# A change to a kernel

A Trainium2 kernel in raw Bass. Each change is traced through the code before it is run; then its result is given, and at the end why.

## The inputs

From the reference program:

~~~python
kernel_name = 'mk_gnn_ffn_d2_gnn_r16_5592f5'
~~~

The reference program's inputs, by name, type and shape:

~~~text
x: float32 [3125, 256]
src: int32 [103125]
dst: int32 [103125]
L0_gnn_W: float32 [4, 64, 256]
L0_gnn_att: float32 [4, 128]
L0_ffn_sW1: float32 [256, 256]
L0_ffn_sb1: float32 [256]
L0_ffn_sW2: float32 [256, 128]
L0_ffn_sb2: float32 [128]
L0_ffn_sW3: float32 [128, 256]
L0_ffn_sb3: float32 [256]
L0_ffn_eW1: float32 [4, 256, 128]
L0_ffn_eb1: float32 [4, 128]
L0_ffn_eW2: float32 [4, 128, 64]
L0_ffn_eb2: float32 [4, 64]
L0_ffn_eW3: float32 [4, 64, 256]
L0_ffn_eb3: float32 [4, 256]
L0_ffn_gW: float32 [256, 4]
L0_ffn_gb: float32 [4]
L1_gnn_W1: float32 [256, 256]
L1_gnn_b1: float32 [256]
L1_gnn_W2: float32 [256, 256]
L1_gnn_b2: float32 [256]
L1_gnn_a: float32 [1]
L1_ffn_attention_mask: float32 [8, 1, 1, 256]
L1_ffn_wr: float32 [256, 1]
L1_ffn_br: float32 [1]
L1_ffn_w1: float32 [256, 1024]
L1_ffn_b1: float32 [1024]
L1_ffn_w2: float32 [1024, 256]
L1_ffn_b2: float32 [256]
~~~

## The kernel

This version passes the check below. Parts that the changes do not touch are left out, as marked.

~~~python
import concourse.bass as bass
from concourse import mybir
from contextlib import ExitStack, contextmanager
FP32 = mybir.dt.float32
BF16 = mybir.dt.bfloat16
FP32R = mybir.dt.float32r
I32 = mybir.dt.int32
ALU = mybir.AluOpType
ACT = mybir.ActivationFunctionType
AXX = mybir.AxisListType.X
N = 3125
P = 125
T = N // P
U = 5
F = 256
KF = F // 128
HEADS = 4
DH = F // HEADS
# ... lines 19 to 38 left out
D1 = DH + 1
# ... lines 40 to 51 left out
CSPLIT = ((0, 112), (112, P))
# ... lines 53 to 75 stand in the diff
    v.drain()
    for u in range(U):
        v.bn_aggr(out=mv[:, u, :], in_=st[:, u, :])
    v.drain()
    v.tensor_copy(MV[:, bass.ds(i * U, U), :], mv[:, :, :])
    v.drain()
# ... lines 82 to 84 left out
def normalize_batch(v, X, H, MV, rstd, i, hready, t_ready, dve, first):
    for u in range(U):
# ... lines 87 to 89 left out
        v.tensor_scalar(H[:, u, :], X[:, bass.ds(t, 1), :].rearrange("p a f -> p (a f)"),
                        MV[:, bass.ds(t, 1), 0:1].rearrange("p a b -> p (a b)"),
                        rstd[:, bass.ds(t, 1)], ALU.subtract, ALU.mult).then_inc(hready, 1)
def setup_phase(k):
    nc = k.nc
    with scope(nc) as (sb, pb, sem):
# ... lines 96 to 98 left out
            def _(pool):
                g = nc.gpsimd
                g.memset(k.ident[:, :], 0.0)
                g.memset(k.ones[:, :], 1.0)
                g.iota(iota_int[:, :], pattern=[[1, P]], base=0, channel_multiplier=0)
                g.drain()
                g.affine_select(out=k.ident[:, :], in_=k.ident[:, :], compare_op=ALU.not_equal, fill=1.0,
                                base=0, pattern=[[-1, 128]], channel_multiplier=1)
                g.tensor_copy(k.iota_row[:, :], iota_int[:, :])
                g.drain()
                g.tensor_copy(k.ident_bf[:, :], k.ident[:, :])
                g.drain()
def transpose_batch(pe, t_, k, H, ps_t, h_ready, ht_ready, t_ready, i, first):
    for b, tiles in enumerate(BANKS):
# ... lines 113 to 120 left out
def edges_and_projection_phase(k):
    nc = k.nc
    v, a, t_, g = nc.vector, nc.scalar, nc.tensor, nc.gpsimd
# ... lines 124 to 130 stand in the diff
        w_rows = sb("w_rows", [128, KF, F], FP32)
# ... lines 132 to 134 left out
        st = sb("bn_st", [P, U, 6], FP32)
        mv = sb("bn_mv", [P, T, 2], FP32)
        std = sb("std", [P, T], FP32)
        rstd = sb("rstd", [P, T], FP32)
        eps = sb("eps", [P, 1], FP32)
# ... lines 140 to 523 left out
# ... lines 524 to 530 stand in the diff
# ... lines 531 to 546 left out
# ... lines 547 to 552 stand in the diff
                    v.tensor_copy(iota_rep[:, gg, :, :], k.iota_row[:, :].unsqueeze(2).to_broadcast([128, P, 2]))
                v.drain()
                top_b = k.top[:, :].unsqueeze(1).to_broadcast([P, T, HEADS])
# ... lines 556 to 567 left out
                def scale(t):
                    dve.wait_ge(first_done, t + 1)
                    v.tensor_tensor(out=full[:, :, :, :], in0=zs[:, bass.ds(t, 1), :].rearrange("p a (h c) -> p (a h) c", h=HEADS).unsqueeze(2)
                                    .to_broadcast([P, HEADS, 2, D1]),
                                    in1=src_exp[:, bass.ds(t, 1), :, :].rearrange("p a h e -> p (a h) e").unsqueeze(3)
                                    .to_broadcast([P, HEADS, 2, D1]), op=ALU.mult).then_inc(scaled, 1)
# ... lines 574 to 582 left out
                def hots(i, first):
                    for u in range(U):
# ... lines 585 to 594 left out
                        for cut, hot in ((k.rowG, row_hot), (k.colG, col_hot)):
                            v.tensor_tensor(out=hot[:, u, :, :, :], in0=iota_rep[:, :, :, :],
                                            in1=cut[:, bass.ds(i * U + u, 1), :, :].rearrange("q a g c -> q (a g) c").unsqueeze(2)
                                            .to_broadcast([128, U, P, 2]), op=ALU.is_equal).then_inc(hot_done, 1)
# ... lines 599 to 726 left out
            def _(pool):
                g.iota(low_i[:, :], pattern=[[P, U]], base=0, channel_multiplier=1)
                g.drain()
                g.tensor_copy(low[:, :], low_i[:, :])
                g.drain().then_inc(consts, 1)
                pool.wait_ge(seg_ready, 1)
                for j in range(U):
                    g.indirect_dma_start(out=win[:, j, :], out_offset=None, in_=k.key_win,
                                         in_offset=bass.IndirectOffsetOnAxis(ap=seg_i[:, j:j + 1], axis=0)).then_inc(k.more_in, 16)
            @block.vector
            def _(dve):
                dve.wait_ge(consts, 1)
                v.tensor_scalar(k.base[:, :], k.base[:, :], float(NSEG), None, ALU.add)
                v.drain()
                v.tensor_scalar(seg_i[:, :], k.base[:, :], float(SROWS - 1), None, ALU.min)
                v.drain().then_inc(seg_ready, 1)
                dve.wait_ge(k.more_in, 16 * U * r)
                cut_keys(nc, v, low, win, rel, rq_i, rq_f, rq, lo)
                v.nop().then_inc(cut_ready, 1)
                dve.wait_ge(cut_psum, 1)
                copy_cut(v, k.rowG, ps_q)
                copy_cut(v, k.colG, ps_l)
                v.drain()
            @block.tensor
            def _(pe):
                pe.wait_ge(cut_ready, 1)
                transpose_cuts(t_, k, rq, lo, ps_q, ps_l).then_inc(cut_psum, 1)
# ... lines 754 to 764 left out
            def _(dve):
                nc.vector.memset(zero[:, :], 0.0)
                nc.vector.drain().then_inc(zero_set, 1)
            @block.sync
            def _(sp):
                sp.wait_ge(k.ed_first, 32)
                sp.wait_ge(k.blk_stored, 32 * U + 32)
                store_last_block(k, sp)
                sp.wait_ge(k.blk_stored, 32 * U + 64)
                sp.wait_ge(zero_set, 1)
                with sp.Fori(0, T) as t:
                    sp.dma_start(k.counts_low[bass.ds(t * P, P), :], zero[:, :]).then_inc(cleared, 16)
                sp.wait_ge(cleared, 16 * T)
# ... lines 778 to 793 left out
            def _(sp):
                sp.sem_inc(stored, 32)
                with sp.Fori(0, T) as i:
                    sp.wait_ge(stored, 32 * (i + 1))
                    sp.dma_start(high[:, :, :], tile(k.counts, i)).then_inc(in_done, 16)
                    sp.dma_start(low[:, :, :], tile(k.counts_low, i)).then_inc(in_done, 16)
                    sp.wait_ge(sum_done, i + 1)
                    sp.dma_start(tile(k.counts, i), high[:, :, :]).then_inc(stored, 16)
                    sp.dma_start(tile(k.counts_low, i), low[:, :, :]).then_inc(stored, 16)
                sp.wait_ge(stored, 32 * (T + 1))
# ... lines 804 to 830 left out
            def _(pe):
                with pe.Fori(0, T) as i:
                    for u in range(U):
                        pe.wait_ge(hot_done, U * i + u + 1)
                        for b, groups in enumerate(HB):
                            for s, gg in enumerate(groups):
                                for c in range(2):
                                    last = t_.matmul(ps[0:P, b, s * P:(s + 1) * P], col_hot[:, gg, :, c], row_hot[:, gg, :, c],
                                                     start=(c == 0), stop=(c == 1))
                        last.then_inc(hist_done, 1)
def transpose_counts_phase(k, name, counts, countsT, with_max):
    nc = k.nc
    v, t_ = nc.vector, nc.tensor
    with scope(nc) as (sb, pb, sem):
# ... lines 845 to 847 left out
        junk = sb(name + "junk", [P, N], BF16)
# ... lines 849 to 855 left out
            def _(sp):
                sp.sem_inc(stored, 16)
                if with_max:
                    for h in range(HEADS):
                        sp.dma_start(es_row[:, h, :].rearrange("q (t p) -> q t p", p=P),
                                     k.es_dram[:, h, :].unsqueeze(0).to_broadcast([P, T, P])).then_inc(es_loaded, 16)
                with sp.Fori(0, T) as i:
                    sp.wait_ge(stored, 16 * (i + 1))
                    sp.dma_start(tile[:, :, :], counts.rearrange("(t p) d -> p t d", p=P)[:, :, bass.ds(i * P, P)]).then_inc(tile_in, 16)
                    sp.wait_ge(tr_done, i + 1)
                    sp.dma_start(countsT[bass.ds(i * P, P), :], tr[:, :]).then_inc(stored, 16)
                sp.wait_ge(stored, 16 * (T + 1))
            @block.tensor
            def _(pe):
                with pe.Fori(0, T) as i:
                    pe.wait_ge(tile_in, 16 * (i + 1))
                    for t in range(T):
                        last = t_.matmul(ps[0:P, t // TQ, (t % TQ) * P:(t % TQ + 1) * P], tile[:, t, :], k.ident_bf[0:P, 0:P],
                                         start=True, stop=True)
                    last.then_inc(tr_psum, 1)
# ... lines 876 to 899 left out
def gat_attend_phase(k, name, planes):
# ... lines 901 to 906 left out
    with scope(nc) as (sb, pb, sem):
# ... lines 908 to 928 left out
        with nc.Block() as block:
            @block.sync
            def _(sp):
                sp.wait_ge(rowsT_ready, 1)
                for j in range(2):
                    sp.dma_start(k.rows_dram[j].rearrange("h t p -> (h t) p"), rowsT[:, j, :]).then_inc(rows_stored, 16)
                sp.wait_ge(rows_stored, 32)
                with sp.Fori(0, HEADS) as h:
                    sp.wait_ge(exp_done, 2 * TT * h + 2)
                    for j in range(2):
                        sp.dma_start(row_b[:, bass.ds(h % 2, 1), j, :].rearrange("p a n -> p (a n)"),
                                     k.rows_dram[j, bass.ds(h, 1)].rearrange("a t p -> a (t p)").to_broadcast([P, N])).then_inc(row_in, 16)
                    for t in range(TT):
                        sp.wait_ge(pv_done, TT * h + t + 1 - last_use(t, RC, TT) + TT)
                        sp.dma_start(cnt[:, t % RC, :], planes[t // T][(t % T) * P:(t % T + 1) * P, :]).then_inc(cz_in[t % RC], 16)
                        sp.dma_start(zt[:, t % RC, :], k.z_dram[t % T, :, bass.ds(h, 1), :].rearrange("p a c -> p (a c)")).then_inc(cz_in[t % RC], 16)
# ... lines 945 to 981 left out
            def _(act):
# ... lines 983 to 990 left out
                def head_sums(h):
# ... lines 992 to 997 left out
                def head(h, first):
# ... lines 999 to 1005 left out
                    for t in range(TT):
# ... lines 1007 to 1010 left out
                        a.activation(e1[:, t % R1, :], row_b[:, bass.ds(h % 2, 1), 0, :].rearrange("p a n -> p (a n)"), ACT.Exp,
                                     bias=es_now[:, 0, t % T:t % T + 1]).then_inc(exp_done, 1)
                        act.wait_ge(e2_free, TT * h + t + 1 - last_use(t, R2, TT) + TT)
                        act.sem_inc(act_passed, 1)
                        a.activation(e2[:, t % R2, :], row_b[:, bass.ds(h % 2, 1), 1, :].rearrange("p a n -> p (a n)"), ACT.Exp,
                                     bias=es_now[:, 1, t % T:t % T + 1]).then_inc(exp_done, 1)
# ... lines 1017 to 1053 left out
def gat_finish_phase(k):
    nc = k.nc
    v = nc.vector
    with scope(nc) as (sb, pb, sem):
        den = sb("den", [P, HEADS, T], FP32)
        st = sb("fin_bn_st", [P, U, 6], FP32)
        mv = sb("fin_bn_mv", [P, U, 2], FP32)
        x_in = sem("x_in_again")
        with nc.Block() as block:
            @block.sync
            def _(sp):
                sp.dma_start(k.X[:, :, :], k.x.rearrange("(t p) f -> p t f", p=P)).then_inc(x_in, 16)
            @block.vector
            def _(dve):
# ... lines 1068 to 1076 left out
                for h in range(HEADS):
                    v.tensor_tensor(out=k.X[:, :, h * DH:(h + 1) * DH], in0=k.X[:, :, h * DH:(h + 1) * DH],
# ... lines 1079 to 1086 stand in the diff
    NM = len(GROUPS)
# ... lines 1088 to 1091 left out
    WHOLE = 2
# ... lines 1093 to 1105 stand in the diff
        ps = pb("ps_sets", [128, 8, 512], FP32)
# ... lines 1107 to 1112 left out
        def data(b):
            return (b + U - 1) % U
        def slots(m):
# ... lines 1116 to 1121 stand in the diff
                sp.sem_inc(bank_free, 2 * U)
# ... lines 1123 to 1127 left out
                def load_cnt(j, m):
                    t0, n = GROUPS[m]
                    for lo_, hi_ in SPLIT:
                        sp.dma_start(cnt[lo_:hi_, t0:t0 + n, :],
                                     k.counts.rearrange("(t p) d -> p t d", p=P)[lo_:hi_, t0:t0 + n, bass.ds(j * QB, QB)]).then_inc(cnt_in[m], 16)
# ... lines 1133 to 1150 left out
            def _(act):
                def scaled(b, h, some):
                    q = HEADS * b + h
                    for u in some:
# ... lines 1155 to 1159 left out
                        a.activation(slope[:, u, :], ps[0:P, BANK[h % 2][u], W3:2 * W3], ACT.Copy,
                                     scale=k.dst_exp[:, bass.ds(U * data(b) + u, 1), h, 1:2].rearrange("p a e -> p (a e)")).then_inc(slope_done, 1)
                def masks(b, h, m, part, first):
# ... lines 1163 to 1177 left out
                    for s in range(*part):
                        a.activation(kinds[:, slots(m)[0] + s, 0, :], ed_b[:, h, :], ACT.Relu, scale=MASK_SCALE,
                                     bias=k.es_mask[:, t0 + s, h:h + 1]).then_inc(mask_done, 1)
# ... lines 1181 to 1197 left out
            def _(dve):
                def make_kinds(b, h, m):
# ... lines 1200 to 1210 left out
                    v.tensor_tensor(out=kinds[:, lo:hi, 1, :], in0=cnt[:, t0:t0 + n, :], in1=kinds[:, lo:hi, 0, :],
                                    op=ALU.subtract).then_inc(kinds_done, n)
# ... lines 1213 to 1219 left out
                def add_parts(h):
                    v.tensor_tensor(out=num[:, h, :, :], in0=both[:, :, 0:D1], in1=both[:, :, D1:2 * D1], op=ALU.add)
# ... lines 1222 to 1238 stand in the diff
                        for m in range(NM):
                            if before:
# ... lines 1241 to 1244 left out
                                if m == 3:
                                    v.drain()
# ... lines 1247 to 1255 stand in the diff
                v.tensor_scalar(minus[:, :, :, :], zparts(k)[:, W0:W0 + WN, :, 1, :, :].rearrange("p t h c d -> p t h (c d)"), -1.0, None, ALU.mult)
# ... lines 1257 to 1259 left out
                with dve.Fori(1, U) as b:
                    block_kinds(b, False)
# ... lines 1262 to 1270 stand in the diff
                for j in range(U):
# ... lines 1272 to 1297 left out
def column(ap):
    return ap.rearrange("(p a) -> p a", a=1)
def moe_phase(k):
    nc = k.nc
    v, a, t_ = nc.vector, nc.scalar, nc.tensor
    X, wr = k.X, k.args
# ... lines 1304 to 1311 stand in the diff
        mv = sb("bn_mv_m", [P, U, 2], FP32)
        MV = k.MV
        std = sb("std_m", [P, T], FP32)
        rstd = sb("rstd_m", [P, T], FP32)
        eps = sb("eps_m", [P, 1], FP32)
        warm = sb("warm_m", [P, 1], FP32)
        w1 = sb("moe_w1", [128, KF, NB1, 128], FP32)
# ... lines 1319 to 1323 left out
        b1 = sb("moe_b1", [128, NB1], FP32)
        b2p = sb("moe_b2p", [128, PAIRS], FP32)
        b2s = sb("moe_b2s", [128, 1], FP32)
        gw = sb("gate_w", [128, KF, EX], FP32)
        gb = sb("gate_b", [EX, 1], FP32)
# ... lines 1329 to 1347 left out
        top = sb("m_top_bits", [P, U, F], FP32)
        half = sb("m_half", [P, U], FP32)
        root_i = sb("m_root_i", [P, U], I32)
# ... lines 1351 to 1356 stand in the diff
        f_done, f_out, share_psum, share_out = sem("m_f_done"), sem("m_f_out"), sem("m_share_psum"), sem("m_share_out")
# ... lines 1358 to 1360 left out
        with nc.Block() as block:
            @block.sync
            def _(sp):
                sp.dma_start(gw[:, :, :], wr["L0_ffn_gW"].rearrange("(q i) e -> i q e", i=128)).then_inc(first_in, 16)
                w1e = wr["L0_ffn_eW1"].rearrange("e (q i) o -> q i e o", i=128)
                w1s = wr["L0_ffn_sW1"].rearrange("(q i) (b o) -> q i b o", i=128, o=128)
# ... lines 1367 to 1373 stand in the diff
                sp.dma_start(b3[0:EX, :], wr["L0_ffn_eb3"]).then_inc(w_in, 16)
                sp.dma_start(b3[EX:EX + 1, :], wr["L0_ffn_sb3"].rearrange("(a f) -> a f", a=1)).then_inc(w_in, 16)
# ... lines 1376 to 1380 left out
                for e in range(EX):
                    sp.dma_start(w2p[:, e, (e % 2) * H2:(e % 2 + 1) * H2], wr["L0_ffn_eW2"][e]).then_inc(w_in, 16)
# ... lines 1383 to 1396 stand in the diff
                                pattern=[[128, PAIRS], [1, 128]], channel_multiplier=-H2)
                g.drain()
# ... lines 1399 to 1404 stand in the diff
                v.drain().then_inc(stats_done, 1)
                v.memset(w2p[:, :, :], 0.0)
                v.drain().then_inc(cleared, 1)
                v.memset(k.pa[:, :, 2 * F:X2].bitcast(FP32), 1.0)
                v.memset(g5[:, :, :], 1.0)
# ... lines 1410 to 1416 stand in the diff
# ... lines 1417 to 1460 left out
                def gated(i):
                    for c in range(PAIRS):
                        for j, (lo, n) in enumerate(HALVES):
                            dve.wait_ge(f_out, FO * i + 2 + 2 * (1 + NB1 + c) + j + 1)
                            dve.wait_ge(share_psum, 2 * PAIRS * i + 2 * c + j + 1)
                            v.tensor_tensor(out=A2p[:, c, lo:lo + n], in0=ps_f[:, j, 0:n], in1=A2p[:, c, lo:lo + n], op=ALU.mult)
                            v.drain().then_inc(share_out, 1)
                def combine(i):
                    for b, tiles in enumerate(BANKS):
                        n = len(tiles)
                        dve.wait_ge(o_done, 3 * i + b + 1)
# ... lines 1472 to 1478 stand in the diff
                    v.drain()
# ... lines 1480 to 1483 left out
                    for _ in range(4):
                        v.scalar_tensor_tensor(out=square[:, :], in0=root[:, :], scalar=-0.5, in1=root[:, :], op0=ALU.mult, op1=ALU.mult)
                        v.drain()
                        v.tensor_tensor(out=square[:, :], in0=square[:, :], in1=half[:, :], op=ALU.mult)
# ... lines 1488 to 1500 stand in the diff
                    v.drain().then_inc(top_split, 1)
                    v.tensor_tensor(out=k.pa[:, bass.ds(i * U, U), 0:F], in0=line[:, :, :], in1=top[:, :, :], op=ALU.subtract)
                    v.drain()
                normalize_batch(v, X, H, MV, rstd, 0, h_ready, t_ready, dve, True)
                normalize_batch(v, X, H, MV, rstd, 1, h_ready, t_ready, dve, False)
                gates(0)
# ... lines 1507 to 1513 stand in the diff
                    gated(i - 1)
# ... lines 1515 to 1521 stand in the diff
                combine(U - 1)
                batch_stats(v, X, st, mv, MV, U - 1)
            @block.scalar
# ... lines 1525 to 1531 stand in the diff
                        act.wait_ge(t_ready, 3 * i + b + 1)
# ... lines 1533 to 1539 stand in the diff
                        a.activation(lgT[:, lo:lo + n], ps_f[0:EX, m % 2, 0:n], ACT.Identity, bias=gb[:, 0:1]).then_inc(f_out, 1)
                        m += 1
                    for o in range(NB1):
                        for lo, n in HALVES:
# ... lines 1544 to 1555 stand in the diff
                    a.drain().then_inc(gt_ready, 1)
                    for c in range(PAIRS):
                        for lo, n in HALVES:
                            act.wait_ge(f_done, FO * i + m + 1)
                            a.activation(A2p[:, c, lo:lo + n], ps_f[:, m % 2, 0:n], ACT.Relu, bias=b2p[:, c:c + 1]).then_inc(f_out, 1)
                            m += 1
                    for lo, n in HALVES:
# ... lines 1563 to 1584 stand in the diff
# ... lines 1585 to 1593 left out
                def layers(i, first=False):
# ... lines 1595 to 1598 left out
                    for lo, n in HALVES:
                        free(m)
                        for q in range(KF):
                            last = t_.matmul(ps_f[0:EX, m % 2, 0:n], gw[:, q, :], HT[:, q, lo:lo + n], start=(q == 0), stop=(q == KF - 1))
# ... lines 1603 to 1608 stand in the diff
                                last = t_.matmul(ps_f[:, m % 2, 0:n], w1[:, q, o, :], HT[:, q, lo:lo + n], start=(q == 0), stop=(q == KF - 1))
# ... lines 1610 to 1615 left out
                    if first:
                        pe.wait_ge(w_in, 16 * (5 + EX))
# ... lines 1618 to 1621 left out
                    for c in range(PAIRS):
                        for j, (lo, n) in enumerate(HALVES):
                            if c == 0:
                                free(m)
                            else:
                                pe.wait_ge(share_out, 2 * (PAIRS * i + c - 1) + j + 1)
# ... lines 1628 to 1638 left out
                    for j, (lo, n) in enumerate(HALVES):
                        pe.wait_ge(share_out, 2 * (PAIRS * (i + 1) - 1) + j + 1)
# ... lines 1641 to 1644 left out
                def outputs(i, first):
                    pe.wait_ge(f_out, FO * (i + 1) + 2)
                    pe.wait_ge(share_out, 2 * PAIRS * (i + 1))
                    for b, tiles in enumerate(BANKS):
                        if not first:
                            pe.wait_ge(o_out, 3 * (i - 1) + b + 1)
                        for s, u in enumerate(tiles):
# ... lines 1652 to 1654 left out
                            for c in range(PAIRS):
                                t_.matmul(dst, A2p[:, c, cols], w3p[:, c, :], start=False, stop=False)
# ... lines 1657 to 1663 stand in the diff
                with pe.Fori(2, U) as i:
                    layers(i - 1)
# ... lines 1666 to 1672 left out
    tiles = slice(i * U, (i + 1) * U)
# ... lines 1674 to 1694 left out
def search_tables(v, k, nib):
# ... lines 1696 to 1702 left out
# ... lines 1703 to 1709 stand in the diff
    NS = U * len(counts)
    TB = NS * U
# ... lines 1712 to 1718 stand in the diff
# ... lines 1719 to 1721 left out
# ... lines 1722 to 1728 stand in the diff
        num = sb(name + "num", [P, T], FP32)
        one = sb(name + "one", [P, T], FP32)
# ... lines 1731 to 1734 left out
        bias = sb(name + "bias", [P, 2, F], FP32)
        slope = sb(name + "slope", [P, 1], FP32)
        st = sb(name + "bn_st", [P, U, 6], FP32)
        mv = sb(name + "bn_mv", [P, U, 2], FP32)
# ... lines 1739 to 1751 left out
        with nc.Block() as block:
            @block.sync
            def _(sp):
# ... lines 1755 to 1767 left out
                w1, b1 = k.args["L1_ffn_w1"], k.args["L1_ffn_b1"]
                sp.dma_start(k.ffn_w1[:, :, :], w1.rearrange("(q i) o -> i q o", i=128)).then_inc(next_in, 16)
                for o in range(HIDDEN // 128):
                    sp.dma_start(k.ffn_b1[:, o:o + 1], column(b1[o * 128:(o + 1) * 128])).then_inc(next_in, 16)
                sp.wait_ge(next_in, 16 * (1 + HIDDEN // 128))
            @block.gpsimd
            def _(pool):
                for j in range(2):
                    pool.dma_start(W[:, j, :, :], k.args[f"L1_gnn_W{j + 1}"].rearrange("(q i) o -> i q o", i=128)).then_inc(w_in, 16)
                    pool.dma_start(bias[:, j, :], k.args[f"L1_gnn_b{j + 1}"].unsqueeze(0).to_broadcast([P, F])).then_inc(b_in, 16)
                pool.dma_start(slope[:, :], k.args["L1_gnn_a"].unsqueeze(0).to_broadcast([P, 1])).then_inc(b_in, 16)
                pool.dma_start(k.wr_b[:, :], k.args["L1_ffn_wr"].rearrange("f a -> a f").to_broadcast([P, F])).then_inc(router_in, 16)
                pool.dma_start(k.br_b[:, :], k.args["L1_ffn_br"].unsqueeze(0).to_broadcast([P, 1])).then_inc(router_in, 16)
# ... lines 1781 to 1789 left out
# ... lines 1790 to 1795 stand in the diff
# ... lines 1796 to 2042 left out
def ffn_phase(k):
    nc = k.nc
    v, a, t_ = nc.vector, nc.scalar, nc.tensor
    X, wr = k.X, k.args
    HB8 = HIDDEN // 128
    NT = (TOPK + P - 1) // P
# ... lines 2049 to 2069 left out
    with scope(nc) as (sb, pb, sem):
        H = sb("f_h", [P, NT, F], FP32)
        xg = sb("f_rows_in", [P, NT, XR], FP32)
        HT = sb("f_hT", [128, 2, KF, QB], FP32)
        w1, b1 = k.ffn_w1, k.ffn_b1
        w2 = sb("f_w2", [128, HB8, F], FP32)
        b2 = sb("f_b2", [P, F], FP32)
        A = sb("f_a", [128, HB8, QB], FP32)
# ... lines 2078 to 2084 stand in the diff
        found = sb("f_found", [P, NR], FP32)
# ... lines 2086 to 2117 left out
        with nc.Block() as block:
            @block.sync
            def _(sp):
                sp.dma_start(b2[:, :], wr["L1_ffn_b2"].unsqueeze(0).to_broadcast([P, F])).then_inc(b_in, 16)
                for lo_, hi_ in SPLIT:
                    sp.dma_start(rows_of_block(k.x_dram, L)[lo_:hi_, :, 0:F], X[lo_:hi_, L * U:T, :]).then_inc(x_stored, 16)
                sp.dma_start(w2[:, :, :], wr["L1_ffn_w2"].rearrange("(q i) o -> i q o", i=128)).then_inc(w_in, 16)
                sp.wait_ge(wt_done, 1)
                sp.dma_start(rows_of_block(k.x_dram, L)[:, :, F:XR], k.stat[:, L * U:T, :]).then_inc(x_stored, 16)
                sp.wait_ge(rest_done, 1)
                for lo_, hi_ in SPLIT:
                    sp.dma_start(k.out.rearrange("(t p) f -> p t f", p=P)[lo_:hi_, (L - 1) * U:T, :], rest[lo_:hi_, :, :]).then_inc(rest_stored, 16)
                sp.wait_ge(x_stored, 48)
                sp.wait_ge(rest_stored, 32)
                sp.wait_ge(y_stored, 16 * NT)
# ... lines 2133 to 2138 stand in the diff
                    for c in range(t0, t0 + n):
# ... lines 2140 to 2266 left out
            def _(act):
# ... lines 2268 to 2271 left out
                def copies(g):
                    t0, n = GROUP[g]
                    for b, tiles in enumerate(banks(g)):
                        act.wait_ge(t_ready, sum(BANKN[0:g]) + b + 1)
                        for s, u in enumerate(tiles):
                            m = ROWS[t0 + u]
                            last = a.activation(HT[:, g % 2, :, u * P:u * P + m],
                                                ps_t[:, b, s * KF * P:(s + 1) * KF * P].rearrange("p (q c) -> p q c", c=P)[:, :, 0:m], ACT.Copy)
                        last.then_inc(ht_ready, 1)
# ... lines 2281 to 2356 left out
        engine.nop()
# ... lines 2358 to 2363 stand in the diff
    def dram(name, shape, dt):
        return nc.dram_tensor(name, shape, dt, kind="Internal").ap()
    k.z_dram = dram("z_dram", [T, P, HEADS, D1], FP32)
# ... lines 2367 to 2371 left out
    k.counts = dram("counts", [N, N], BF16)
    k.countsT = dram("countsT", [N, N], BF16)
    k.counts_low = dram("counts_low", [N, N], BF16)
    k.countsT_low = dram("countsT_low", [N, N], BF16)
    with scope(nc) as (sb, pb, sem):
# ... lines 2377 to 2389 left out
        k.MV = sb("row_stats", [P, T, 2], FP32)
# ... lines 2391 to 2396 stand in the diff
            setup_phase(k)
            edges_and_projection_phase(k)
            rounds = nc.values_load(k.rounds[0:1, 0:1], min_val=1, max_val=(SROWS * SEG) // WIN)
            with nc.sbuf_tensor("ed_rows", [P, HEADS, QB], FP32) as k.ed_b, nc.sbuf_tensor("blk", [P, T * QB + 1], BF16) as blk_mem:
                k.blk = blk_mem[:, 0:T * QB].rearrange("p (t d) -> p t d", t=T)
# ... lines 2402 to 2407 stand in the diff
                        more_counts_phase(k)
                    transpose_counts_phase(k, "th_", k.counts, k.countsT, True)
# ... lines 2410 to 2417 left out
        k.pa = sb("parts_a", [P, T, X2], FP32R)
        k.ring = sb("ring", [P, RB, U, QB], BF16)
        k.rstd = sb("conv_rstd", [P, T], FP32)
# ... lines 2421 to 2424 left out
        k.eps = sb("x_eps", [P, 1], FP32)
# ... lines 2426 to 2434 left out
        k.above = sb("above", [P, NQ - 1], FP32)
# ... lines 2436 to 2447 stand in the diff
        'L1_ffn_b1', 'L1_ffn_w2', 'L1_ffn_b2']
def kernel(**inputs):
# ... lines 2450 to 2455 left out
    for name in _INS:
        a = _np.ascontiguousarray(inputs[name])
        arrays[f"in_{name}_dram"] = a
        args[name] = nc.dram_tensor(f"in_{name}_dram", a.shape, _mybir.dt.from_np(a.dtype), kind="ExternalInput").ap()
    args["out"] = nc.dram_tensor("out_0_dram", (3125, 256), _mybir.dt.float32, kind="ExternalOutput").ap()
# ... lines 2461 to 2463 left out
~~~

## The check

Each version is built for the chip and then run in the instruction-level simulator with its race detector on. The run must end, and the outputs must be finite and agree with the reference within bounds. A version can fail by a data race, a semaphore race, a deadlock, NaN or inf, wrong values, a read of memory that it has not written, or a refusal by the build. The simulator fills memory that was never written with NaN and refuses most reads of bytes that still belong to an earlier tile.

## Change 1, to the kernel above

~~~diff
--- before.py
+++ after.py
@@ -53,23 +53,37 @@
 class Env:
     pass
 @contextmanager
-def scope(nc):
+def scope(nc, k=None):
     with ExitStack() as ctx:
+        own = ExitStack()
         sems = []
         def sb(name, shape, dt):
             return ctx.enter_context(nc.sbuf_tensor(name, shape, dt))
         def pb(name, shape, dt):
             return ctx.enter_context(nc.psum_tensor(name, shape, dt))
         def sem(name):
-            sems.append(ctx.enter_context(nc.semaphore(name)))
+            sems.append(own.enter_context(nc.semaphore(name)))
             return sems[-1]
         yield sb, pb, sem
-        if sems:
-            with nc.Block() as block:
-                @block.sync
-                def _(sp):
-                    for s in sems:
-                        sp.sem_clear(s)
+        if k is not None:
+            k.past.close()
+            k.past, k.past_sems = own, sems
+        else:
+            if sems:
+                with nc.Block() as block:
+                    @block.sync
+                    def _(sp):
+                        for s in sems:
+                            sp.sem_clear(s)
+            own.close()
+def clear_past(k, pool):
+    for s in k.past_sems:
+        pool.sem_clear(s)
+def clear_past_phase(k):
+    with k.nc.Block() as block:
+        @block.gpsimd
+        def _(pool):
+            clear_past(k, pool)
 def batch_stats(v, X, st, mv, MV, i):
     for u in range(U):
         v.bn_stats(out=st[:, u, :], in_=X[:, bass.ds(i * U + u, 1), :].rearrange("p a f -> p (a f)"))
@@ -124,7 +138,7 @@
     NB = 2 * U
     LAST = E - (KROWS - 1) * KROW
     KSPLIT = ((0, 112), (112, KROWS))
-    with scope(nc) as (sb, pb, sem):
+    with scope(nc, k) as (sb, pb, sem):
         X = k.X
         zs = k.arena[:, :].bitcast(FP32).rearrange("p (t s) -> p t s", t=T)[:, :, 0:HEADS * D1]
         HT = sb("hT_batch", [128, 2, KF, QB], FP32)
@@ -524,7 +538,7 @@
 def count_phase(k):
     nc = k.nc
     v, a, t_ = nc.vector, nc.scalar, nc.tensor
-    with scope(nc) as (sb, pb, sem):
+    with scope(nc, k) as (sb, pb, sem):
         iota_rep = sb("iota_rep", [128, U, P, 2], BF16)
         hots = U * U * P * 2
         row_hot, col_hot = (k.x_mem[:, :, :].rearrange("p t f -> p (t f)").bitcast(BF16)[:, c * hots:(c + 1) * hots]
@@ -547,6 +561,9 @@
         def zpart(t, c):
             return zparts(k)[:, bass.ds(t, 1), :, :, c, :].rearrange("p a h e d -> p (a h) e d")
         with nc.Block() as block:
+            @block.gpsimd
+            def _(pool):
+                clear_past(k, pool)
             @block.vector
             def _(dve):
                 for gg in range(U):
@@ -1079,8 +1096,22 @@
                                     in1=k.acc[:, h, :, 0:DH], op=ALU.add)
                 v.drain()
                 layernorm_stats(nc, dve, v, k.X, st, mv, k.MV)
+                v.memset(k.num[:, :, :, :], 0.0)
+                v.drain()
 GROUPS = ((0, 4), (4, 4), (8, 4), (12, 4), (16, 4), (20, 5))
 RING = 3
+LAST_DATA = U - 2
+def head_shares(v, k):
+    v.tensor_scalar(k.den[:, :, :, :], k.num[:, :, :, DH:D1], 1e-16, None, ALU.max)
+    v.drain()
+    v.reciprocal(k.den[:, :, :, :], k.den[:, :, :, :])
+    v.drain()
+    v.tensor_tensor(out=k.num[:, :, :, 0:DH], in0=k.num[:, :, :, 0:DH], in1=k.den[:, :, :, :].to_broadcast([P, HEADS, U, DH]), op=ALU.mult)
+    v.drain()
+def add_heads(v, k, block):
+    x = k.X[:, bass.ds(U * block, U), :].rearrange("p u (h d) -> p h u d", h=HEADS)
+    v.tensor_tensor(out=x, in0=x, in1=k.num[:, :, :, 0:DH], op=ALU.add)
+    v.drain()
 def gat_separable_phase(k):
     nc = k.nc
     v, a, t_ = nc.vector, nc.scalar, nc.tensor
@@ -1093,13 +1124,12 @@
     WHOLE_HEADS = (0, 1)
     W0, WN = GROUPS[WHOLE]
     SETS = U * HEADS
-    with scope(nc) as (sb, pb, sem):
+    with scope(nc, k) as (sb, pb, sem):
         cnt, ed_b = k.blk, k.ed_b
         kinds = sb("kinds", [P, RING * SLOTS, 2, QB], BF16)
         slope = sb("set_slope", [P, U, W3], FP32)
         both = sb("set_both", [P, U, W3], FP32)
-        num = sb("set_num", [P, HEADS, U, D1], FP32)
-        den = sb("set_den", [P, HEADS, U, 1], FP32)
+        num, den = k.num, k.den
         st = sb("set_bn_st", [P, U, 6], FP32)
         mv = sb("set_bn_mv", [P, U, 2], FP32)
         minus = sb("z_minus", [P, WN, HEADS, W3], BF16)
@@ -1116,6 +1146,9 @@
             first = SLOTS * (m % RING)
             return first, first + GROUPS[m][1]
         with nc.Block() as block:
+            @block.gpsimd
+            def _(pool):
+                clear_past(k, pool)
             @block.sync
             def _(sp):
                 sp.sem_inc(group_done, NM - 1)
@@ -1222,17 +1255,6 @@
                     v.drain()
                     v.tensor_tensor(out=num[:, h, :, :], in0=num[:, h, :, :], in1=both[:, :, 2 * D1:W3], op=ALU.add)
                     v.drain()
-                def shares():
-                    v.tensor_scalar(den[:, :, :, :], num[:, :, :, DH:D1], 1e-16, None, ALU.max)
-                    v.drain()
-                    v.reciprocal(den[:, :, :, :], den[:, :, :, :])
-                    v.drain()
-                    v.tensor_tensor(out=num[:, :, :, 0:DH], in0=num[:, :, :, 0:DH], in1=den[:, :, :, :].to_broadcast([P, HEADS, U, DH]), op=ALU.mult)
-                    v.drain()
-                def add_to_x(b):
-                    x = k.X[:, bass.ds(U * data(b), U), :].rearrange("p u (h d) -> p h u d", h=HEADS)
-                    v.tensor_tensor(out=x, in0=x, in1=num[:, :, :, 0:DH], op=ALU.add)
-                    v.drain()
                 def block_kinds(b, first):
                     for h in range(HEADS):
                         before = None if first and h == 0 else (b, h - 1) if h else (b - 1, HEADS - 1)
@@ -1247,9 +1269,9 @@
                                     add_parts((h - 1) % HEADS)
                             if not first:
                                 if m == 4 and h == 0:
-                                    shares()
+                                    head_shares(v, k)
                                 if m == 5 and h == 0:
-                                    add_to_x(b - 1)
+                                    add_heads(v, k, data(b - 1))
                                 if m == 4 and h == 1:
                                     batch_stats(v, k.X, st, mv, k.MV, data(b - 1))
                             make_kinds(b, h, m)
@@ -1262,9 +1284,6 @@
                 add_full(U - 1, HEADS - 1, ORDER)
                 v.drain()
                 add_parts(HEADS - 1)
-                shares()
-                add_to_x(U - 1)
-                batch_stats(v, k.X, st, mv, k.MV, data(U - 1))
             @block.tensor
             def _(pe):
                 parts = zparts(k)
@@ -1304,8 +1323,9 @@
     EX, H2 = 4, 64
     NB1 = 6
     PAIRS = EX // 2
+    KNOWN = (slice(0, LAST_DATA * U), slice((LAST_DATA + 1) * U, T))
     FO = 2 * (1 + NB1 + PAIRS + 1)
-    with scope(nc) as (sb, pb, sem):
+    with scope(nc, k) as (sb, pb, sem):
         H = sb("h_moe", [P, U, F], FP32)
         HT = sb("hT_moe", [128, KF, QB], FP32)
         st = sb("bn_st_m", [P, U, 6], FP32)
@@ -1351,6 +1371,7 @@
         root = sb("m_root", [P, U], FP32)
         square = sb("m_square", [P, U], FP32)
         top_split, hi_out = sem("m_top_split"), sem("m_hi_out")
+        bias2_in, shared_in = sem("m_bias2_in"), sem("m_shared_in")
         cleared, first_in, bias_in, w_in = sem("m_cleared"), sem("m_first_in"), sem("m_bias_in"), sem("m_w_in")
         picks_done, stats_done, std_done = sem("m_picks"), sem("m_stats"), sem("m_std")
         h_ready, t_ready, ht_ready = sem("m_h_ready"), sem("m_t_ready"), sem("m_ht_ready")
@@ -1367,7 +1388,7 @@
                 for q in range(KF):
                     sp.dma_start(w1[:, q, 0:EX, :], w1e[q]).then_inc(first_in, 16)
                 for q in range(KF):
-                    sp.dma_start(w1[:, q, EX:NB1, :], w1s[q]).then_inc(first_in, 16)
+                    sp.dma_start(w1[:, q, EX:NB1, :], w1s[q]).then_inc(shared_in, 16)
                 sp.dma_start(w3p[:, :, :], wr["L0_ffn_eW3"].rearrange("(a b) i o -> (b i) a o", b=2)).then_inc(w_in, 16)
                 sp.dma_start(w2s[:, :, :], wr["L0_ffn_sW2"].rearrange("(q i) o -> i q o", i=128)).then_inc(w_in, 16)
                 sp.dma_start(w3s[:, :], wr["L0_ffn_sW3"]).then_inc(w_in, 16)
@@ -1383,14 +1404,9 @@
             @block.gpsimd
             def _(pool):
                 g = nc.gpsimd
-                pool.dma_start(gb[:, :], column(wr["L0_ffn_gb"])).then_inc(bias_in, 16)
-                for e in range(EX):
-                    pool.dma_start(b1[:, e:e + 1], column(wr["L0_ffn_eb1"][e])).then_inc(bias_in, 16)
-                for b in range(2):
-                    pool.dma_start(b1[:, EX + b:EX + b + 1], column(wr["L0_ffn_sb1"][b * 128:(b + 1) * 128])).then_inc(bias_in, 16)
                 for c in range(PAIRS):
-                    pool.dma_start(b2p[:, c:c + 1], wr["L0_ffn_eb2"].rearrange("(c b) i -> c (b i)", b=2)[c].rearrange("(p a) -> p a", a=1)).then_inc(bias_in, 16)
-                pool.dma_start(b2s[:, :], column(wr["L0_ffn_sb2"])).then_inc(bias_in, 16)
+                    pool.dma_start(b2p[:, c:c + 1], wr["L0_ffn_eb2"].rearrange("(c b) i -> c (b i)", b=2)[c].rearrange("(p a) -> p a", a=1)).then_inc(bias2_in, 16)
+                pool.dma_start(b2s[:, :], column(wr["L0_ffn_sb2"])).then_inc(bias2_in, 16)
                 g.memset(pick[:, :, :], 1.0)
                 g.drain()
                 g.affine_select(out=pick[:, :, :], in_=pick[:, :, :], compare_op=ALU.is_ge, fill=0.0, base=0,
@@ -1399,6 +1415,7 @@
                 g.affine_select(out=pick[:, :, :], in_=pick[:, :, :], compare_op=ALU.is_ge, fill=0.0, base=H2 - 1,
                                 pattern=[[-128, PAIRS], [-1, 128]], channel_multiplier=H2)
                 g.drain().then_inc(picks_done, 1)
+                clear_past(k, pool)
             @block.vector
             def _(dve):
                 v.memset(eps[:, :], EPS)
@@ -1410,7 +1427,8 @@
                 for e in range(EX):
                     v.memset(prio[:, :, e], float(EX - e))
                 dve.wait_ge(std_done, 1)
-                v.reciprocal(rstd[:, :], std[:, :])
+                for tiles in KNOWN:
+                    v.reciprocal(rstd[:, tiles], std[:, tiles])
                 v.drain()
                 def bc(s):
                     return s[:, :].unsqueeze(2).to_broadcast([P, U, EX])
@@ -1472,7 +1490,7 @@
                         rows = X[:, bass.ds(i * U + tiles[0], n), :].rearrange("p t f -> p (t f)")
                         v.tensor_tensor(out=rows, in0=ps_o[0:P, b, 0:n * F], in1=rows, op=ALU.add)
                         v.drain().then_inc(o_out, 1)
-                def inverse_root(i):
+                def inverse_root(out, i):
                     v.tensor_scalar(half[:, :], mv[:, :, 1], EPS, None, ALU.add)
                     v.drain()
                     v.tensor_scalar(root_i[:, :], half[:, :].bitcast(I32), 1, None, ALU.logical_shift_right)
@@ -1488,13 +1506,13 @@
                         v.drain()
                         v.scalar_tensor_tensor(out=root[:, :], in0=square[:, :], scalar=1.5, in1=root[:, :], op0=ALU.add, op1=ALU.mult)
                         v.drain()
-                    v.tensor_copy(k.rstd[:, bass.ds(i * U, U)], root[:, :])
+                    v.tensor_copy(out[:, bass.ds(i * U, U)], root[:, :])
                     v.drain()
                 def lines(i):
                     for u in range(U):
                         t = i * U + u
                         v.tensor_scalar(line[:, u, :], row_of(X, t), MV[:, bass.ds(t, 1), 0:1].rearrange("p a b -> p (a b)"),
-                                        root[:, u:u + 1], ALU.subtract, ALU.mult)
+                                        k.rstd[:, bass.ds(t, 1)], ALU.subtract, ALU.mult)
                     v.drain()
                     dve.wait_ge(hi_out, i + 1)
                     v.tensor_scalar(top[:, :, :].bitcast(I32), line[:, :, :].bitcast(I32), HI_MASK, None, ALU.bitwise_and)
@@ -1507,7 +1525,11 @@
                 gated(0)
                 combine(0)
                 batch_stats(v, X, st, mv, MV, 0)
-                inverse_root(0)
+                inverse_root(k.rstd, 0)
+                head_shares(v, k)
+                add_heads(v, k, LAST_DATA)
+                batch_stats(v, X, st, mv, MV, LAST_DATA)
+                inverse_root(rstd, LAST_DATA)
                 with dve.Fori(2, U) as i:
                     normalize_batch(v, X, H, MV, rstd, i, h_ready, t_ready, dve, False)
                     gates(i - 1)
@@ -1515,7 +1537,7 @@
                     lines(i - 2)
                     combine(i - 1)
                     batch_stats(v, X, st, mv, MV, i - 1)
-                    inverse_root(i - 1)
+                    inverse_root(k.rstd, i - 1)
                 gates(U - 1)
                 gated(U - 1)
                 lines(U - 2)
@@ -1525,7 +1547,8 @@
             def _(act):
                 act.sem_inc(f_out, 2)
                 act.wait_ge(stats_done, 1)
-                a.activation(std[:, :], MV[:, :, 1], ACT.Sqrt, bias=eps[:, 0:1])
+                for tiles in KNOWN:
+                    a.activation(std[:, tiles], MV[:, tiles, 1], ACT.Sqrt, bias=eps[:, 0:1])
                 a.drain().then_inc(std_done, 1)
                 def copies(i):
                     for b, tiles in enumerate(BANKS):
@@ -1533,7 +1556,7 @@
                         n = len(tiles)
                         a.activation(HT[:, :, tiles[0] * P:(tiles[0] + n) * P].rearrange("p q (u c) -> p u q c", c=P),
                                      ps_t[:, b, 0:n * KF * P].rearrange("p (u q c) -> p u q c", u=n, c=P), ACT.Copy).then_inc(ht_ready, 1)
-                def layers(i):
+                def layers(i, lines):
                     m = 0
                     for lo, n in HALVES:
                         act.wait_ge(f_done, FO * i + m + 1)
@@ -1544,12 +1567,16 @@
                             act.wait_ge(f_done, FO * i + m + 1)
                             a.activation(A1[:, o, lo:lo + n], ps_f[:, m % 2, 0:n], ACT.Relu, bias=b1[:, o:o + 1]).then_inc(f_out, 1)
                             m += 1
+                        if o and lines:
+                            hi_row(i - 2, o - 1)
                         if o == 1:
                             act.wait_ge(lg_max, i + 1)
                             a.activation(ge[:, :, :], lg[:, :, :], ACT.Exp).then_inc(lg_exp, 1)
                         if o == 3:
                             act.wait_ge(top_done, i + 1)
                             a.activation(g3[:, :], g3[:, :], ACT.Exp).then_inc(top_exp, 1)
+                    if not lines:
+                        act.wait_ge(bias2_in, 16 * (PAIRS + 1))
                     act.wait_ge(gt_psum, i + 1)
                     a.activation(gT[:, 0:4 * P], ps_t[0:EX + 1, 0, 0:4 * P], ACT.Copy)
                     a.activation(gT[:, 4 * P:QB], ps_t[0:EX + 1, 1, 0:P], ACT.Copy)
@@ -1563,22 +1590,31 @@
                         act.wait_ge(f_done, FO * i + m + 1)
                         a.activation(A2s[:, lo:lo + n], ps_f[:, m % 2, 0:n], ACT.Relu, bias=b2s[:, 0:1]).then_inc(f_out, 1)
                         m += 1
-                def hi_rows(i):
-                    act.wait_ge(top_split, i + 1)
-                    a.activation(k.pa[:, bass.ds(i * U, U), F:2 * F], top[:, :, :], ACT.Copy)
-                    a.drain().then_inc(hi_out, 1)
+                def hi_row(i, u):
+                    if u == 0:
+                        act.wait_ge(top_split, i + 1)
+                    a.activation(k.pa[:, bass.ds(i * U + u, 1), F:2 * F].rearrange("p a f -> p (a f)"), top[:, u, :], ACT.Copy)
+                    if u == U - 1:
+                        a.drain().then_inc(hi_out, 1)
+                act.dma_start(gb[:, :], column(wr["L0_ffn_gb"])).then_inc(bias_in, 16)
+                for e in range(EX):
+                    act.dma_start(b1[:, e:e + 1], column(wr["L0_ffn_eb1"][e])).then_inc(bias_in, 16)
+                for b in range(2):
+                    act.dma_start(b1[:, EX + b:EX + b + 1], column(wr["L0_ffn_sb1"][b * 128:(b + 1) * 128])).then_inc(bias_in, 16)
                 act.sem_inc(hi_out, 1)
                 copies(0)
-                act.wait_ge(bias_in, 16 * (2 + EX + 2 + PAIRS))
-                layers(0)
+                act.wait_ge(bias_in, 16 * (1 + NB1))
+                layers(0, False)
                 copies(1)
-                with act.Fori(2, U) as i:
-                    layers(i - 1)
+                layers(1, False)
+                copies(2)
+                with act.Fori(3, U) as i:
+                    layers(i - 1, True)
                     copies(i)
-                    hi_rows(i - 2)
-                layers(U - 1)
+                layers(U - 1, True)
                 a.activation(warm[:, :], eps[:, :], ACT.Sqrt)
-                hi_rows(U - 2)
+                for u in range(U):
+                    hi_row(U - 2, u)
             @block.tensor
             def _(pe):
                 def transposes(i, first):
@@ -1603,6 +1639,8 @@
                         last.then_inc(f_done, 1)
                         m += 1
                     for o in range(NB1):
+                        if first and o == EX:
+                            pe.wait_ge(shared_in, 16 * KF)
                         for lo, n in HALVES:
                             free(m)
                             for q in range(KF):
@@ -1657,7 +1695,7 @@
                             last = t_.matmul(dst, A2s[:, cols], w3s[:, :], start=False, stop=True)
                         last.then_inc(o_done, 1)
                 transposes(0, True)
-                pe.wait_ge(first_in, 16 * (1 + 2 * KF))
+                pe.wait_ge(first_in, 16 * (1 + KF))
                 layers(0, True)
                 transposes(1, False)
                 outputs(0, True)
@@ -1703,7 +1741,7 @@
     v.drain()
     v.tensor_tensor(out=k.step[:, 0, :], in0=k.step[:, 0, :], in1=k.above_i[:, :], op=ALU.bitwise_xor)
     v.drain()
-def convolutions_phase(k, name, counts, countsT):
+def convolutions_phase(k, name, counts, countsT, later):
     nc = k.nc
     v, a, t_ = nc.vector, nc.scalar, nc.tensor
     X = k.X
@@ -1712,7 +1750,7 @@
     NB = 4 * U
     RF = 5
     STEPS = [counts, countsT, counts, countsT]
-    with scope(nc) as (sb, pb, sem):
+    with scope(nc, later) as (sb, pb, sem):
         pa, ring, rstd, c_in = k.pa, k.ring, k.rstd, k.c_in
         pb_ = sb(name + "parts_b", [P, T, X2], FP32R)
         ROWS = [pa, pb_, pa, pb_]
@@ -1722,7 +1760,7 @@
         meansT = spare_mem[:, 0:KF * QB].rearrange("p (q c) -> p q c", q=KF)
         spare = spare_mem[0:P].rearrange("p (u f) -> p u f", u=U)
         full = sb(name + "full", [P, U, F], FP32)
-        raw = sb(name + "raw", [P, U, F + 1], FP32)
+        raw = k.num_mem[:, 0:U * (F + 1)].rearrange("p (u f) -> p u f", u=U)
         std = sb(name + "std", [P, T], FP32)
         eps = k.eps
         tab_i = sb(name + "tab_i", [P, T + NQ], I32)
@@ -1790,6 +1828,8 @@
                 g.affine_select(out=k.earlier[:, :], in_=k.ones_b[:, :], compare_op=ALU.is_gt, fill=0.0, base=0,
                                 pattern=[[1, P]], channel_multiplier=-1)
                 g.drain().then_inc(ints_done, 1)
+                if later:
+                    clear_past(k, pool)
                 for i in range(U - 1):
                     tiles = slice(i * U, (i + 1) * U)
                     pool.wait_ge(weights_done, i + 1)
@@ -2078,7 +2118,7 @@
         std = sb("f_std", [P, T], FP32)
         warm = sb("f_warm", [P, 1], FP32)
         rest = sb("f_rest", [P, 2 * U, F], FP32)
-        junk = sb("f_junk", [P, U, F], FP32)
+        junk = H[:, 0:U, :]
         ge = sb("f_ge", [P, NQ - 1, T], BF16)
         cnt_b = sb("f_cnt_b", [P, NQ], BF16)
         ind = sb("f_ind", [P, NQ - 1], FP32)
@@ -2133,6 +2173,7 @@
             @block.gpsimd
             def _(pool):
                 g_ = nc.gpsimd
+                clear_past(k, pool)
                 pool.wait_ge(ids_done, 1)
                 pool.wait_ge(x_stored, 48)
                 for g, (t0, n) in enumerate(GROUP):
@@ -2358,6 +2399,7 @@
 def program(nc, **args):
     k = Env()
     k.nc = nc
+    k.past, k.past_sems = ExitStack(), []
     (k.x, k.src, k.dst, k.L0_gnn_W, k.L0_gnn_att) = (args[n] for n in ("x", "src", "dst", "L0_gnn_W", "L0_gnn_att"))
     k.args = args
     k.out = args["out"]
@@ -2391,6 +2433,9 @@
         k.top = sb("es_top", [P, HEADS], FP32)
         k.es_mask = sb("es_mask", [P, T, HEADS], FP32)
         k.dst_exp = sb("dst_exp", [P, T, HEADS, 2], FP32)
+        k.num_mem = sb("head_sums", [P, HEADS * U * D1], FP32)
+        k.num = k.num_mem[:, :].rearrange("p (h u c) -> p h u c", h=HEADS, u=U)
+        k.den = sb("head_shares", [P, HEADS, U, 1], FP32)
         k.x_mem = sb("X", [128, T, F], FP32)
         k.X = k.x_mem[0:P]
         with nc.sbuf_tensor("arena", [P, ARENA], BF16) as k.arena:
@@ -2402,6 +2447,7 @@
                 count_phase(k)
                 with nc.If_cmp(rounds.val, 2, "IS_GE"):
                     enter_branch(nc)
+                    clear_past_phase(k)
                     clear_low_phase(k)
                     with nc.Fori(1, rounds) as r:
                         more_windows_phase(k, r)
@@ -2436,12 +2482,14 @@
         k.above_i = sb("above_i", [P, NQ - 1], I32)
         with nc.If_cmp(rounds.val, 2, "IS_GE"):
             enter_branch(nc)
-            convolutions_phase(k, "two", [k.counts, k.counts_low], [k.countsT, k.countsT_low])
+            clear_past_phase(k)
+            convolutions_phase(k, "two", [k.counts, k.counts_low], [k.countsT, k.countsT_low], None)
         with nc.Else():
             enter_branch(nc)
-            convolutions_phase(k, "one", [k.counts], [k.countsT])
+            convolutions_phase(k, "one", [k.counts], [k.countsT], k)
         nc.end_all_ifs()
         ffn_phase(k)
+        k.past.close()
 _INS = ['x', 'src', 'dst', 'L0_gnn_W', 'L0_gnn_att', 'L0_ffn_sW1', 'L0_ffn_sb1', 'L0_ffn_sW2', 'L0_ffn_sb2', 'L0_ffn_sW3',
         'L0_ffn_sb3', 'L0_ffn_eW1', 'L0_ffn_eb1', 'L0_ffn_eW2', 'L0_ffn_eb2', 'L0_ffn_eW3', 'L0_ffn_eb3', 'L0_ffn_gW',
         'L0_ffn_gb', 'L1_gnn_W1', 'L1_gnn_b1', 'L1_gnn_W2', 'L1_gnn_b2', 'L1_gnn_a', 'L1_ffn_wr', 'L1_ffn_br', 'L1_ffn_w1',
~~~

### Trace

1. The hunks in order.
- `scope(nc, k)` keeps semaphores in `own`. At exit it closes the older `k.past` and stores its own list. `clear_past` clears that list from gpsimd in a later block.
- Edges, count, separable, moe and the "one" convolutions use that form. The count, separable, moe, "one" and ffn gpsimd programs call `clear_past`. Both two-round branches call `clear_past_phase`.
- `num` and `den` become `k.num_mem` (1300 fp32) and `k.den`. `gat_finish` zeroes `k.num`.
- The separable tail (`shares`, `add_to_x`, `batch_stats` for the last block) moves into moe as block `LAST_DATA`. `KNOWN` skips that block.
- Moe gains `bias2_in` and `shared_in`. The gb and b1 loads move to the ACT queue, `hi_rows` becomes `hi_row`, `lines` reads `k.rstd`, and `inverse_root` takes an output.
- Convolution `raw` aliases `k.num_mem`, and ffn `junk` aliases `H[:, 0:U, :]`.

2. Could a semaphore be reused before it is cleared? The edges scope leaves its list in `k.past`. Count allocates its own while those are still held, so numbers do not collide. Count's pool clears the edges list after the edges block has ended, and `k.past.close()` runs only when count's scope exits. Emission order therefore puts the clear before the free.

3. The branches. After count, the two-round branch clears count's list with `clear_past_phase`. Its inner scopes allocate other numbers, because `k.past` stays open. The Else branch emits `gat_separable_phase`, which clears count's list itself and then replaces it. Moe clears separable's list, which is already zero on the two-round path. After moe, "two" clears moe's list by `clear_past_phase` and passes `later=None`, so it clears its own. "one" clears it by `if later: clear_past(k, pool)`. Ffn clears the list of "one", untouched zeros if "two" ran. Every runtime path clears each list once before reuse, and `k.past.close()` ends the build.

4. Does anything still wait on a semaphore being cleared? The cleared lists belong to phases whose blocks are over. `k.more_in`, `k.blk_stored` and `k.ed_first` outlive phases already. Their allocation is left out.

5. Block identity. `data(b) = (b + U - 1) % U`: b = 0..4 gives 4, 0, 1, 2, 3. The removed tail handled `data(4)` = 3 = `LAST_DATA`. Inside separable, stats for `data(b - 1)`, b = 1..4, cover 4, 0, 1, 2. `KNOWN` is tiles 0:15 and 20:25, exactly those. ACT's Sqrt and the DVE reciprocal touch only written MV.

6. Is block 3 complete before its first reader? DVE runs normalize 0 and 1, gates, gated, combine(0), stats(0), `inverse_root(k.rstd, 0)`, then `head_shares`, `add_heads`, `batch_stats(..., LAST_DATA)`, `inverse_root(rstd, LAST_DATA)`. Normalize of block 3 is in the Fori at i = 3. `inverse_root` reads `mv[:, :, 1]`, just written by `batch_stats`, which drains after bn_aggr and again at its end. It writes `rstd[:, 15:20]` and drains. `k.num` was finished by `add_parts(HEADS - 1)`, which drains before the block ends.

7. The two-round path enters moe with `k.num` zero. `den` = max(0, 1e-16), its reciprocal is about 1e16, and 0 times that is 0. X is unchanged and finite.

8. `root` is now overwritten by the block 3 computation before `lines(0)`. The `lines` code reads `k.rstd[:, bass.ds(t, 1)]` instead, stored by `inverse_root(k.rstd, 0)`. Trip i = 2 runs `lines(0)`, then `inverse_root(k.rstd, 1)`. Trip 3 runs `lines(1)`. Each read follows a drained write of its block.

9. Could ACT and DVE lock up on `top_split`? ACT runs layers 0, copies 1, layers 1, copies 2, then layers 2 with `hi_row(0, o - 1)` for o = 1..5, so u = 0..4.
- The first `hi_row` waits for `top_split` >= 1. DVE posts it in `lines(0)` of trip 2, after `gated(1)`, which needs only layers(1) output. `lines(0)` needs `hi_out` >= 1, given by `sem_inc(hi_out, 1)`.
- Layers 3 needs `top_split` 2, from `lines(1)` after `gated(2)`. That wants layers(2) finished, and `hi_out` is 2 by then.
- Layers 4 needs 3, from `lines(2)`. The tail waits for 4, from `lines(3)` after `gated(4)`; `lines(3)` needs `hi_out` 4 = 1 + 3.
No cycle appears.

10. Is `top` overwritten under a split copy? `lines(i)` writes `top` after waiting for `hi_out` >= i + 1, and that increment rides on a drain after u = 4, so all five reads are done. The DVE subtraction beside those reads only reads `top`, and its `k.pa` columns 0:F are disjoint from F:2F.

11. Load counts. `bias_in`: gb 1 + experts 4 + shared 2 = 7, and the wait is `16 * (1 + NB1)` = 112. `bias2_in`: 2 + 1 = 3, waited for in layers 0 and 1 before A2p and A2s. `first_in`: 1 + KF, waited for as such. `shared_in`: KF, waited for at o == EX = 4, before `w1[:, q, 4]` is read. Each wait asks for the full total, which the Trainium skill on DMA names as the value that proves the data landed. ACT may issue plain copies.

12. Shapes. `raw` takes 5 * 257 = 1285 of 1300 elements. `k.num` is 4 * 5 * 65 = 1300. In convolutions and ffn, `k.num` is dead, since its last use is in moe.

13. Space. The persistent growth is 5200 + 80 bytes. Convolutions drop 5140 and ffn drops 5120, so they grow by 140 and 160. Separable had these buffers already. Edges, count and moe grow by 5280; their totals cannot be formed from printed lines.

14. Can `junk` collide with `H` in ffn? `H` is [P, NT, F]. HT holds QB = 5 * P columns with two group buffers, which points to NT above 5. The users of `junk` and the writer of `H` are left out. The gathers wait for `ids_done`, but the `junk` order is not visible.

15. Forecast: the counts, branches and handshakes close. The riskiest new access is the late update of X block 3, closed by its DVE position before the Fori that normalizes it together with the drain that ends `add_heads`. What remains open is unseen space in edges, count or moe and the `junk` alias. A pass is expected.

Verdict before the run: it passes the check (chance of passing: 80 in 100).

### Result

The version passed the check. It also gave the right result on a Trainium2 chip.

## Why change 1 passed

A near version read memory that it had not written, or went out of bounds:

~~~text
RuntimeError: Attempt to read data for sbuf tensor row_stats (id: 17) accessed memory that's partially uninitialized
~~~

From that version to this one:

~~~diff
--- before.py
+++ after.py
@@ -1324,4 +1324,5 @@
     NB1 = 6
     PAIRS = EX // 2
+    KNOWN = (slice(0, LAST_DATA * U), slice((LAST_DATA + 1) * U, T))
     FO = 2 * (1 + NB1 + PAIRS + 1)
     with scope(nc, k) as (sb, pb, sem):
@@ -1427,5 +1428,6 @@
                     v.memset(prio[:, :, e], float(EX - e))
                 dve.wait_ge(std_done, 1)
-                v.reciprocal(rstd[:, :], std[:, :])
+                for tiles in KNOWN:
+                    v.reciprocal(rstd[:, tiles], std[:, tiles])
                 v.drain()
                 def bc(s):
@@ -1546,5 +1548,6 @@
                 act.sem_inc(f_out, 2)
                 act.wait_ge(stats_done, 1)
-                a.activation(std[:, :], MV[:, :, 1], ACT.Sqrt, bias=eps[:, 0:1])
+                for tiles in KNOWN:
+                    a.activation(std[:, tiles], MV[:, tiles, 1], ACT.Sqrt, bias=eps[:, 0:1])
                 a.drain().then_inc(std_done, 1)
                 def copies(i):
~~~

The easiest place to break was the row statistics of block 3. `data(U - 1)` = (4 + 4) % 5 = 3, and the change removes `batch_stats(v, k.X, st, mv, k.MV, data(U - 1))` from the separable phase. On the one-round path, moe therefore starts with `MV[:, 15:20, :]` unwritten. ACT runs its Sqrt near the start of moe, before DVE reaches the moved `batch_stats(v, X, st, mv, MV, LAST_DATA)`.

`KNOWN` keeps it right: it gives tiles 0:15 and 20:25, so Sqrt and the first reciprocal skip block 3. DVE later fills that block's MV and stores its inverse root by `inverse_root(rstd, LAST_DATA)`, before the Fori whose trip i = 3 normalizes it.

The near version read `MV[:, :, 1]` whole, and the run refused a read of `row_stats`, the name of `k.MV`, as "partially uninitialized". The rule comes from the check and that message: every byte that an ordinary read like this Sqrt's covers must have been written. Before the change, the separable tail wrote block 3 before moe began. By the code, the near version's stray values in `rstd[:, 15:20]` would be overwritten before use; that version on a chip was not run.

The trace in hindsight. The forecast was right. Step 5 decided it: blocks 4, 0, 1 and 2 have statistics, block 3 does not, and `KNOWN` is exactly the other 20 tiles. Step 6 closed the later half, the stats and inverse root before trip 3. The recounts hold: waits of 7 and 3 loads, 1285 of 1300 elements, and 5280 bytes of growth. The pass settles the open space doubt of step 13 for the build, and shows no fault from the `junk` alias of step 14 in that run. Step 14's "NT above 5" was a guess, and step 4 on `k.more_in`, `k.blk_stored` and `k.ed_first` rested on left-out lines.

To carry over. When the last block of a computation is moved into the next phase, look for whole-array reads at the start of that phase and check that they leave out the part not yet written, on each branch that leads there.
